# A change to a kernel

A Trainium2 kernel in raw Bass. Each change is traced through the code before it is run; then its result is given, and at the end why.

## The inputs

From the reference program:

~~~python
kernel_name = 'mk_xattn_ffn_d2_seqx_r8_27bf2f'
~~~

The reference program's inputs, by name, type and shape:

~~~text
x: float32 [4, 256, 128]
ctx_1024: float32 [4, 256, 128]
L0_xattn_Wq: float32 [128, 128]
L0_xattn_bq: float32 [128]
L0_xattn_Wk: float32 [128, 128]
L0_xattn_bk: float32 [128]
L0_xattn_Wv: float32 [128, 128]
L0_xattn_bv: float32 [128]
L0_xattn_Wo: float32 [128, 128]
L0_xattn_bo: float32 [128]
L0_ffn_gate_w1: float32 [128, 128]
L0_ffn_gate_b1: float32 [128]
L0_ffn_gate_w2: float32 [8, 128]
L0_ffn_gate_b2: float32 [8]
L0_ffn_W1: float32 [512, 128]
L0_ffn_b1: float32 [512]
L0_ffn_W2: float32 [128, 512]
L0_ffn_b2: float32 [128]
L0_ffn_TW1: float32 [8, 512, 128]
L0_ffn_Tb1: float32 [8, 512]
L0_ffn_TW2: float32 [8, 128, 512]
L0_ffn_Tb2: float32 [8, 128]
L1_xattn_wq_w: float32 [128, 1024]
L1_xattn_wq_b: float32 [1024]
L1_xattn_wk_w: float32 [128, 1024]
L1_xattn_wk_b: float32 [1024]
L1_xattn_wv_w: float32 [128, 1024]
L1_xattn_wv_b: float32 [1024]
L1_xattn_mk: float32 [1, 128, 1024]
L1_xattn_mv: float32 [1, 128, 1024]
L1_xattn_wo_w: float32 [1024, 128]
L1_xattn_wo_b: float32 [128]
L1_ffn_Wr: float32 [128, 8]
L1_ffn_router_bias: float32 [8]
L1_ffn_Wg: float32 [4, 128, 64]
L1_ffn_Wu: float32 [4, 128, 64]
L1_ffn_Wd: float32 [4, 64, 128]
L1_ffn_conv_w: float32 [4, 1, 128]
L1_ffn_conv_b: float32 [128]
~~~

## The kernel

This version passes the check below. Parts that the changes do not touch are left out, as marked.

~~~python
from contextlib import ExitStack
import numpy as np
import concourse.bass as bass
from concourse import mybir
F32 = mybir.dt.float32
BF16 = mybir.dt.bfloat16
ALU = mybir.AluOpType
ACT = mybir.ActivationFunctionType
AX = mybir.AxisListType
P = 128
B, S, D = 4, 256, 128
T = B * S
NT = T // P
TB = S // P
H = 16
DK0 = D // H
DK1 = 64
MEM = 128
KT1 = (S + MEM) // P
E, F = 8, 512
J = P // E
FC = F // P
EM, EI = 4, 64
# ... lines 24 to 26 left out
CUBIC = 0.044715
# ... lines 28 to 32 left out
PACK = {}
def _pack(name, *widths):
    at = 0
    for key, w in widths:
# ... lines 37 to 44 left out
ROWS = {}
_at = 0
for _k, _w in (("bv0", D), ("bo0", D), ("b2", D), ("bo1", D), ("convb", D), ("rb", E), ("bv1", H * DK1)):
    ROWS[_k] = (_at, _w)
    _at += _w
N_ROWS = _at
# ... lines 51 to 66 stand in the diff
    step("norm", (0, 0))
    small("k0", (0,), "a", everything)
    step("split", (1,))
    small("xt0", (0,), "a", everything)
# ... lines 71 to 93 left out
        at = 0
# ... lines 95 to 179 left out
    beside = [
        [("gate", (2,), ""), ("u1", (3, 0), "a")],
        [("u1", (3, 1), "a"), ("y1", (2,), "v")],
        [("cubic", (3,), ""), ("norm", (2, 2), ""), ("k1", (1, 1), "a")],
        [("tanh", (3,), "A"), ("xt2", (1,), "a"), ("k1", (1, 2), "a")],
        [("gate", (3,), ""), ("k1", (1, 3), "a"), ("xt2", (2,), "a")],
        [("y1", (3,), "v"), ("k1", (1, 4), "a")],
# ... lines 187 to 251 stand in the diff
    for kind, readers in (("gu", "av"), ("weigh", ""), ("ht", "a"), ("pass", ""), ("f3", "v")):
        place([(kind, (B - 1,), readers)] if kind == "pass" else
              [(kind, (t,), readers) for t in range(NT - TB, NT)], everything)
    return units
def xattn_ffn_kernel(nc, x, ctx_t, early, late, rows, tw1, tw2, wq1, wk1, wv1, wo1, mem_k, mem_v, out):
    units = schedule()
    index, count, read_count, when_read = {}, {}, {}, {}
    last_of_bank, before = {}, []
    for kind, key, banks, readers in units:
        count[kind] = count.get(kind, 0) + 1
        index[kind, key] = (count[kind], banks)
        before.append([last_of_bank.get(k) for k in banks])
        for who in readers or "v":
# ... lines 265 to 268 left out
    with ExitStack() as ctx:
        def sb(name, shape, dt=F32):
            return ctx.enter_context(nc.sbuf_tensor(name, shape, dt))
        sems = {}
        def sem(name):
            if name not in sems:
                sems[name] = ctx.enter_context(nc.semaphore(name))
            return sems[name]
        psum = ctx.enter_context(nc.psum_tensor("psum", [P, 8, 512], F32))
        scores1 = psum[:, 2:6, :].rearrange("p (j b) n -> p j (b n)", j=2)[:, :, 0:KT1 * S]
        r_q = sb("r_q", [P, 2 * H * S])
        r_k = sb("r_k", [P, 2 * H * S])
        r_p = sb("r_p", [P, 4096])
        r_w = sb("r_w", [P, 6144])
# ... lines 283 to 290 stand in the diff
        q_stack, k_stack = stack[:2], stack[2:]
        p0 = r_p[:, :].rearrange("p (n j k s) -> p n j k s", n=4, j=2, k=2)
        p1 = r_p[:, 0:4 * KT1 * S].rearrange("p (n k s) -> p n k s", n=4, k=KT1)
        mw1 = r_p[:, 0:B * F].rearrange("p (b f) -> p b f", b=B)
        mw2 = r_p[:, B * F:2 * B * F].rearrange("p (c b h) -> p c b h", c=FC, b=B)
        qk_f = [r_w[:, i * T:(i + 1) * T] for i in range(2)]
        rest = [r_w[:, 2 * T:3 * T], r_v[:, 4 * T:5 * T]]
# ... lines 298 to 304 stand in the diff
        ff_u = [r_o[:, b * 1024:(b + 1) * 1024] for b in range(B)]
        ff_y = [r_q[:, 4096 + b * 1024:4096 + (b + 1) * 1024] for b in range(B)]
# ... lines 307 to 319 stand in the diff
        late_sb = sb("late_sb", [P, N_LATE])
        rows_sb = sb("rows_sb", [P, N_ROWS])
        def pk(key, p=P):
            name, at, w = PACK[key]
            return (early_sb if name == "early" else late_sb)[0:p, at:at + w]
# ... lines 325 to 328 left out
        xt = sb("xt", [P, T])
        stats = sb("stats", [P, NT, 6])
        mv = sb("mv", [P, NT, 2])
        veps = sb("veps", [P, NT])
# ... lines 333 to 343 stand in the diff
        hsum = sb("hsum", [P, B])
        gate_relu = rden1[:, 1, :]
        gcol = sb("gcol", [P, B])
        gdiag = sb("gdiag", [P, B, J])
# ... lines 348 to 350 left out
        key_sum = late_sb[:, PACK["w1"][1]:PACK["w1"][1] + 4 * S].rearrange("p (n j s) -> p n j s", n=2, j=2)
# ... lines 352 to 354 left out
        def row(key):
            at, w = ROWS[key]
            return rows_sb[:, at:at + w]
        ident = pk("ident")
        scratch = nc.dram_tensor("parts_dram", [2, B, 3, DK0, H, S], BF16).ap()
        def ready(eng, kind, *key):
            n, banks = index[kind, key]
            eng.wait_ge(sem(kind + "_filled"), n)
            return banks[0]
        def bank(n, cols=slice(0, 512), parts_=slice(0, P)):
            return psum[parts_, n, cols]
        x_tiles = x.rearrange("(t p) d -> p t d", p=P)
        out_tiles = out.rearrange("(t p) d -> p t d", p=P)
        def load_k_stack(queue, b):
            to, of = k_stack[b % 2], scratch[1, b].rearrange("n d h s -> n d (h s)")
            loaded = sem(f"stack_loaded{b % 2}")
            for at, n in ((0, 1), (2, 2)):
                queue.dma_start(to[at * DK0:(at + 2) * DK0].rearrange("p h s -> p (h s)"),
                                of[n].unsqueeze(0).to_broadcast([2, DK0, H * S])).then_inc(loaded, 16)
# ... lines 374 to 383 left out
        def _(sp):
            sp.dma_start(xs[0][:, 0:TB, :], x_tiles[:, 0:TB, :]).then_inc(sem("x_first_loaded"), 16)
            sp.dma_start(early_sb[:, :], early).then_inc(sem("early_loaded"), 16)
# ... lines 387 to 398 left out
                                 part[i][n][:, b * S:(b + 1) * S]).then_inc(sem("qk"[i] + "_stored"), 16)
            def store_maxima(b):
                sp.wait_ge(sem("t0_read_v"), b + 1)
                sp.dma_start(q_stack[b % 2][NM0:P], nmt0[:, :]).then_inc(sem("max0_stored"), 16)
            store_parts(0, 1)
            store_parts(0, 0)
            sp.wait_ge(sem("k_stack_cleared"), 1)
            sp.wait_ge(sem("k_stored"), 3 * 16)
            load_k_stack(sp, 0)
            sp.wait_ge(sem("q_stack_cleared"), 1)
            sp.wait_ge(sem("q_stored"), 3 * 16)
            load_q_stack(sp, 0)
            sp.dma_start(rows_sb[:, :], rows.broadcast_to([P, N_ROWS])).then_inc(sem("rows_loaded"), 16)
            sp.dma_start(late_sb[:, :], late).then_inc(sem("late_loaded"), 16)
            store_parts(1, 1)
            store_parts(1, 0)
            sp.wait_ge(sem("k_stack_cleared"), 2)
            sp.wait_ge(sem("k_stored"), 2 * 3 * 16)
            load_k_stack(sp, 1)
            sp.wait_ge(sem("q_stored"), 2 * 3 * 16)
# ... lines 419 to 423 left out
            sp.wait_ge(sem("k_stored"), B * 3 * 16)
            sp.wait_ge(sem("q_stored"), B * 3 * 16)
            half = tw_sb[0].shape[1] // 2
            tw_halves = [((tw_sb[i][:, j * half:(j + 1) * half], w[:, j * half:(j + 1) * half]), "tw_loaded")
                         for i, w in enumerate((tw1, tw2)) for j in range(2)]
# ... lines 429 to 435 stand in the diff
                if 0 < b < 3:
                    sp.wait_ge(sem(f"stack_loaded{(b + 1) % 2}"), 5 * 16 * ((b + 1) // 2 + 1))
                for (to, of), loaded in weights[b]:
                    sp.dma_start(to, of).then_inc(sem(loaded), 16)
                if b + 2 < B:
# ... lines 441 to 451 stand in the diff
            sp.wait_ge(sem("out_stored"), 16 * NT)
        @block.tensor
        def _(pe):
            def matmul(o, w, m, start=True, stop=True):
                return nc.tensor.matmul(o, w, m, start=start, stop=stop, skip_group_check=True)
            def k0(o, b):
                if b == 0:
                    pe.wait_ge(sem("ctx_first_loaded"), 16)
                    pe.wait_ge(sem("early_loaded"), 16)
# ... lines 461 to 463 left out
            def v0_(o, half):
                for t in range(4):
                    at = half * 512 + t * P
                    mm = matmul(bank(o, slice(t * P, (t + 1) * P)), ctx_sb[:, at:at + P], pk("wv0"))
# ... lines 468 to 528 left out
                pe.wait_ge(sem("wk1_loaded"), 16)
# ... lines 530 to 550 left out
            def u1(o, b, c2):
                if b == 0 and c2 == 0:
                    pe.wait_ge(sem("m1_read_v"), 4)
                for j in range(2):
                    c = 2 * c2 + j
                    mm = matmul(bank(o, slice(j * S, (j + 1) * S)), mw1[:, b, c * P:(c + 1) * P],
                                xt[:, b * S:(b + 1) * S])
                return mm
            def y1(o, b):
# ... lines 560 to 562 left out
                for t in range(TB):
# ... lines 564 to 566 left out
                    mm = matmul(bank(o, slice(t * P, (t + 1) * P)), gwide[:, b, :], pk("tb2"), start=False)
                return mm
            def q1(o, b, c):
# ... lines 570 to 601 stand in the diff
                for kt in range(KT1):
                    for j in range(2):
                        h = 2 * hp + j
# ... lines 605 to 611 stand in the diff
                return mm
            def w1(o, b):
                pe.wait_ge(sem("wo1_loaded"), 16)
                for c in range(H // 2):
                    pe.wait_ge(sem("o1_read_v"), (H // 2) * b + c + 1)
                    for t in range(TB):
                        mm = matmul(bank(o, slice(t * P, (t + 1) * P)), ct1[b % 2][:, c, t * P:(t + 1) * P],
# ... lines 619 to 621 left out
            def rt(o, b):
                pe.wait_ge(sem("xt3_read_a"), b + 1)
                for t in range(TB):
                    at = (b * TB + t) * P
                    mm = matmul(bank(o, slice(t * E, (t + 1) * E)), xt[:, at:at + P], pk("wr"))
# ... lines 627 to 629 left out
            def ht(o, t):
                pe.wait_ge(sem("hid_ready"), t + 1)
                for c in range(2):
                    mm = nc.tensor.transpose(bank(o, slice(c * P, (c + 1) * P)), hid[t % 2][:, c * P:(c + 1) * P],
                                             ident)
                return mm
            def f3(o, t):
# ... lines 637 to 642 left out
                for c in range(2):
                    mm = matmul(bank(o, slice(0, D)), hidt[t % 2][:, c * P:(c + 1) * P],
                                pk("wd")[:, c * D:(c + 1) * D], start=False, stop=(c == 1))
# ... lines 646 to 652 stand in the diff
                "xt2": lambda o, h: transposes(2, o, h), "xt3": lambda o, h: transposes(3, o, h),
            }
            for (kind, key, banks, _), earlier in zip(units, before):
                if not banks:
# ... lines 657 to 660 left out
                emit[kind](banks[0], *key).then_inc(sem(kind + "_filled"), 1)
        @block.scalar
        def _(act):
            def done(ins, kind):
                return ins.then_inc(sem(kind + "_read_a"), 1)
            for kind, key, banks, readers in units:
# ... lines 667 to 669 left out
                if kind in ("k0", "q0"):
                    i, b = (1 if kind == "k0" else 0), key[0]
                    for to in (qk_f[i], part[i][0]):
                        ins = nc.scalar.activation(to[:, b * S:(b + 1) * S], bank(o, slice(0, S)), ACT.Identity,
                                                   bias=pk("bk0" if i else "bq0"))
                    done(ins, kind)
                elif kind == "mid":
                    i = key[0]
                    act.wait_ge(sem("rest_ready"), 2 - i)
                    nc.scalar.activation(part[i][1][:, S:T], rest[i][:, S:T], ACT.Copy).then_inc(sem("mid_ready"), 1)
                elif kind in ("xt0", "xt1", "xt2", "xt3"):
                    layer, b = int(kind[2]), key[0]
                    if layer == 1:
                        act.wait_ge(sem("q0_filled"), b + 1)
# ... lines 684 to 690 stand in the diff
                    n = H * b + h
                    if n >= 8:
                        act.wait_ge(sem("o0_filled"), (n - 8) // 4 + 1)
                    nc.scalar.activation(p0[:, n // 2 % 4, n % 2].rearrange("p k s -> p (k s)"), bank(o), ACT.Exp,
# ... lines 695 to 707 left out
                elif kind in ("k1", "q1"):
                    b, c = key
                    if kind == "k1" and b == 0 and c == 0:
# ... lines 711 to 727 stand in the diff
                        act.wait_ge(sem("mb_read_v"), 1)
                        act.wait_ge(sem("w0_filled"), B)
                        act.wait_ge(sem("m1_filled"), 4)
                    for j in range(2):
                        c = 2 * c2 + j
                        of = bank(o, slice(j * S, (j + 1) * S))
                        nc.scalar.activation(ff_u[b][:, c * S:(c + 1) * S], of, ACT.Identity, bias=mb1[:, c, b:b + 1])
                        ins = nc.scalar.activation(ff_y[b][:, c * S:(c + 1) * S], of, ACT.Square,
                                                   bias=mb1_root[:, c, b:b + 1], scale=CUBIC ** 0.5)
                    ins.then_inc(sem("u1_read_a"), 1)
                elif kind == "tanh":
                    b = key[0]
                    act.wait_ge(sem("cubic_ready"), b + 1)
# ... lines 741 to 759 stand in the diff
                    t = key[0]
                    if t >= 2:
                        act.wait_ge(sem("gu_read_v"), t - 1)
                    nc.scalar.activation(gu_t[t % 2], bank(o, slice(0, 256)), ACT.Tanh,
                                         scale=0.5).then_inc(sem("gu_read_a"), 1)
                elif kind == "ht":
# ... lines 766 to 768 left out
                    nc.scalar.activation(hidt[t % 2], bank(o, slice(0, 256)), ACT.Copy).then_inc(sem("ht_read_a"), 1)
        @block.gpsimd
        def _(pool):
            steps = [0]
            def then(ins):
                steps[0] += 1
                ins.then_inc(sem("pool_step"), 1)
                pool.wait_ge(sem("pool_step"), steps[0])
# ... lines 777 to 784 left out
            def clear_keys(i):
                words = r_k[:, (2 + i) * half_k:(3 + i) * half_k]
                then(nc.gpsimd.memset(words, 0.0))
                nc.gpsimd.memset(r_k[96:P, (2 + i) * half_k:(3 + i) * half_k], BF16_ONES).then_inc(
                    sem("k_stack_cleared"), 1)
                pool.wait_ge(sem("k_stack_cleared"), i + 1)
            def less_first(i):
                pool.wait_ge(sem("k0_read_a" if i else "q0_read_a"), B)
                nc.gpsimd.tensor_tensor(rest[i][:, S:T], qk_f[i][:, S:T], part[i][0][:, S:T], ALU.subtract).then_inc(
                    sem("rest_ready"), 1)
                pool.wait_ge(sem("rest_ready"), 2 - i)
            def less_second(i):
                pool.wait_ge(sem("mid_ready"), 2 - i)
                nc.gpsimd.tensor_tensor(part[i][2][:, S:T], rest[i][:, S:T], part[i][1][:, S:T],
                                        ALU.subtract).then_inc(sem("low_ready"), 1)
# ... lines 800 to 810 left out
            less_second(0)
            nc.gpsimd.memset(v0[:, :, :, :].rearrange("p t h e -> p (t h e)"), 1.0).then_inc(sem("v0_ones"), 1)
# ... lines 813 to 820 stand in the diff
                    ins = nc.gpsimd.tensor_tensor(xb[layer][:, t, :], xs[layer][:, t, :], row(key), ALU.add)
                ins.then_inc(sem("bias_added"), 1)
            for b in range(B):
                pool.wait_ge(sem("xn_ready"), b + 1)
                add_bias(0, b, "bo0")
            for b in range(B):
# ... lines 827 to 838 stand in the diff
                add_bias(2, b, "bo1")
            def finish_layer(b):
                inverse_root(3, b)
                pool.wait_ge(sem("xn_ready"), 3 * B + b + 1)
                add_bias(3, b, "convb")
                pool.wait_ge(sem("bias_added"), 3 * B + b + 1)
# ... lines 845 to 852 stand in the diff
                    to = key_sum[:, pair % 2]
                    then(nc.gpsimd.tensor_tensor(to, p1[:, n:n + 2, 0, :], p1[:, n:n + 2, 1, :], ALU.add))
                    nc.gpsimd.tensor_tensor(to, to, p1[:, n:n + 2, 2, :], ALU.add).then_inc(sem("key_sum_ready"), 1)
                    if b and hp == 2:
                        finish_layer(b - 1)
            finish_layer(B - 1)
            pool.wait_ge(sem("xt3_read_a"), B)
            of, to, term = xt[:, T - S:T], conv[:, T - S:T], key_sum[:, 0, 0, :]
            then(nc.gpsimd.tensor_scalar(to, of, pk("convw")[:, KC - 1:KC], None, ALU.mult))
            for k in range(KC - 1):
                back = KC - 1 - k
                then(nc.gpsimd.tensor_scalar(term, of, pk("convw")[:, k:k + 1], None, ALU.mult))
                ins = nc.gpsimd.tensor_tensor(to[:, back:], to[:, back:], term[:, 0:S - back], ALU.add)
                if k < KC - 2:
                    then(ins)
            ins.then_inc(sem("last_conv_ready"), 1)
        @block.vector
        def _(dve):
            steps = [0]
            def then(ins):
                steps[0] += 1
                ins.then_inc(sem("vector_step"), 1)
                dve.wait_ge(sem("vector_step"), steps[0])
            def signal(ins, kind):
                return ins.then_inc(sem(kind + "_read_v"), 1)
            def moments(layer, b):
# ... lines 879 to 884 left out
                ins.then_inc(sem("mv_ready"), 1)
# ... lines 886 to 901 left out
            dve.wait_ge(sem("early_loaded"), 16)
# ... lines 903 to 907 left out
            def gate(b):
                dve.wait_ge(sem("tanh_ready"), b + 1)
                nc.vector.scalar_tensor_tensor(ff_y[b], ff_y[b], 1.0, ff_u[b], ALU.add, ALU.mult).then_inc(
                    sem("ffy_ready"), 1)
            def routing(b):
# ... lines 913 to 933 left out
                then(nc.vector.reciprocal(inverse, total))
                then(nc.vector.tensor_tensor(cw, cw, inverse.unsqueeze(2).to_broadcast([P, TB, E]), ALU.mult))
                nc.vector.tensor_tensor(stay[:, tiles], cw[:, :, EM], cw[:, :, EM + 2], ALU.add)
                nc.vector.tensor_scalar(cw[:, :, 0:EM], cw[:, :, 0:EM], 0.5, None, ALU.mult).then_inc(
# ... lines 938 to 945 stand in the diff
                    back = KC - 1 - k
                    ins = nc.vector.scalar_tensor_tensor(to[:, back:], of[:, 0:S - back], pk("convw")[:, k:k + 1],
                                                         to[:, back:], ALU.mult, ALU.add)
                    if k < KC - 2:
                        then(ins)
                ins.then_inc(sem("conv_ready"), 1)
            def pass_through(b):
                dve.wait_ge(sem("route_ready"), b + 1)
                dve.wait_ge(sem("bias_added"), 3 * B + b + 1)
# ... lines 955 to 958 left out
                for t in range(b * TB, (b + 1) * TB):
                    ins = nc.vector.tensor_scalar(xn[:, t, :], xn[:, t, :], 0.0, router[:, 3, t, EM + 3:EM + 4],
                                                  ALU.max, ALU.mult)
                then(ins)
                nc.vector.tensor_tensor(xs[2][:, both, :], xs[2][:, both, :], xn[:, both, :], ALU.add).then_inc(
                    sem("pass_ready"), 1)
            for kind, key, banks, readers in units:
# ... lines 966 to 1028 left out
                elif kind in ("w0", "w1"):
                    b, layer = key[0], 0 if kind == "w0" else 2
                    dve.wait_ge(sem("bias_added"), layer * B + b + 1)
# ... lines 1032 to 1037 left out
                elif kind == "v1":
                    t, half = key
                    cols = slice(half * 512, (half + 1) * 512)
# ... lines 1041 to 1060 stand in the diff
                    dve.wait_ge(sem("gc_read_v"), 1)
                    for b in range(B):
                        ins = nc.vector.tensor_scalar(gdiag[:, b, :], pk("delta"), gcol[:, b:b + 1], None, ALU.mult)
                    ins.then_inc(sem("gdiag_ready"), 1)
                    for b in range(B):
                        ins = nc.vector.tensor_scalar(gwide[:, b, :], ident, 0.0, gcol[:, b:b + 1], ALU.mult, ALU.add)
                    then(ins)
                    ins = nc.vector.tensor_scalar(gwide[:, :, :].rearrange("p b n -> p (b n)"),
# ... lines 1069 to 1091 left out
                elif kind == "y1":
                    b = key[0]
                    dve.wait_ge(sem("bias_added"), B + b + 1)
                    signal(nc.vector.scalar_tensor_tensor(
                        xs[2][:, b * TB:(b + 1) * TB, :].rearrange("p t d -> p (t d)"), bank(o, slice(0, S)), 0.5,
                        xb[1][:, b * TB:(b + 1) * TB, :].rearrange("p t d -> p (t d)"), ALU.mult, ALU.add), kind)
# ... lines 1098 to 1113 stand in the diff
                    if b == 0 and hp == 0:
                        dve.wait_ge(sem("y1_filled"), B)
                    if b >= 2 and hp == 0:
# ... lines 1117 to 1119 left out
                    signal(nc.vector.tensor_tensor(ct1[b % 2][:, hp, :], bank(o, slice(0, S)), rd, ALU.mult), "o1")
# ... lines 1121 to 1128 left out
                elif kind == "weigh":
# ... lines 1130 to 1135 left out
                    nc.vector.tensor_tensor(
                        hid[t % 2].rearrange("p (e i) -> p e i", e=EM), w.rearrange("p (e i) -> p e i", e=EM),
                        router[:, 3, t, 0:EM].unsqueeze(2).to_broadcast([P, EM, EI]), ALU.mult).then_inc(
# ... lines 1139 to 1177 left out
    pack["before"] = np.tile(np.tril(np.ones((E, E), np.float32), -1).reshape(1, -1), (P, 1))
# ... lines 1179 to 1196 left out
def kernel(**inputs):
# ... lines 1198 to 1201 left out
    for name, a in _layout(inputs).items():
        a = np.ascontiguousarray(a)
        arrays[f"in_{name}"] = a
        args.append(nc.dram_tensor(f"in_{name}", a.shape, F32, kind="ExternalInput").ap())
    args.append(nc.dram_tensor("out_x", (T, D), F32, kind="ExternalOutput").ap())
# ... lines 1207 to 1209 left out
~~~

## The check

Each version is built for the chip and then run in the instruction-level simulator with its race detector on. The run must end, and the outputs must be finite and agree with the reference within bounds. A version can fail by a data race, a semaphore race, a deadlock, NaN or inf, wrong values, a read of memory that it has not written, or a refusal by the build. The simulator fills memory that was never written with NaN and refuses most reads of bytes that still belong to an earlier tile.

## Change 1, to the kernel above

~~~diff
--- before.py
+++ after.py
@@ -51,16 +51,23 @@
 def schedule():
     units = []
     ring = [0]
-    everything, wide, narrow0, narrow1 = tuple(range(8)), (0, 1, 2, 3, 4, 5), (0, 1, 5, 7), (0, 1)
+    everything, wide, narrow0, narrow1 = tuple(range(8)), (0, 1, 2, 3, 4, 5), (0, 1, 5, 7), (0, 1, 7)
     def small(kind, key, readers, banks):
         units.append((kind, key, (banks[ring[0] % len(banks)],), readers))
         ring[0] += 1
+    def double(kind, key, readers, banks):
+        ring[0] += ring[0] % 2
+        at = ring[0] % len(banks)
+        units.append((kind, key, banks[at:at + 2], readers))
+        ring[0] += 2
     def step(kind, key, engines="v"):
         units.append((kind, key, (), engines))
     def place(todo, banks):
         for kind, key, readers in todo:
             if readers in ("", "A"):
                 step(kind, key, "a" if readers else "v")
+            elif kind == "a1":
+                double(kind, key, readers, banks)
             else:
                 small(kind, key, readers, banks)
     step("moments", (0, 0))
@@ -187,65 +194,66 @@
         [("k1", (1, 5), "a"), ("norm", (2, 3), ""), ("k1", (1, 6), "a")],
         [("xt2", (3,), "a"), ("k1", (1, 7), "a")],
     ]
-    for c in range(H // 2):
-        for h in (2 * c, 2 * c + 1):
-            for qt in range(TB):
-                small("a1", (0, h, qt), "v", wide)
+    pairs = H // 2
+    for c in range(pairs):
+        for qt in range(TB):
+            double("a1", (0, c, qt), "v", wide)
         place(beside[c], wide)
-        if c + 2 < H // 2:
+        if c + 2 < pairs:
             small("q1", (0, c + 2), "a", wide)
+    step("parts1", (0,))
+    small("q1", (1, 0), "a", wide)
+    small("q1", (1, 1), "a", wide)
     small("t1", (0,), "v", wide)
-    small("q1", (1, 0), "av", wide)
+    for qt in range(TB):
+        double("a1", (1, 0, qt), "v", wide)
     for half in range(2):
         small("v1", (3, half), "v", wide)
-    portions = 3 * (H // 2)
-    filled = portions - 2
-    last_layer_from = (0, 8, 15)
-    def ahead(b):
-        todo = []
-        for c in range(H // 2):
-            q, k = ([(kind, (b, c + 1), "av")] if c + 1 < H // 2 and (kind == "q1" or b > 1) else []
-                    for kind in ("q1", "k1"))
-            maxima = [("a1", (b, h, qt), "v") for h in (2 * c, 2 * c + 1) for qt in range(TB)]
-            todo += q + maxima[0:2] + k + maxima[2:4]
-        at = [len(todo) * i // filled for i in range(filled + 1)]
-        return [todo[at[i]:at[i + 1]] for i in range(filled)] + [[] for _ in range(portions - filled)]
     def last_layer(b):
         return [[("xt3", (b,), "a")],
                 [("rt", (b,), "a"), ("conv", (b,), ""), ("gu", (2 * b,), "av")],
                 [("route", (b,), ""), ("gu", (2 * b + 1,), "av")],
-                [],
                 [("weigh", (2 * b,), ""), ("weigh", (2 * b + 1,), "")],
-                [],
                 [("ht", (2 * b,), "a"), ("ht", (2 * b + 1,), "a"), ("pass", (b,), "")],
                 [("f3", (2 * b,), "v")], [("f3", (2 * b + 1,), "v")]]
-    for b in range(B):
-        beside = ahead(b + 1) if b + 1 < B else [[] for _ in range(portions)]
+    last_layer_from = (0, 3, 5)
+    finishing = [[] for _ in range(3 * pairs)]
+    for i, first in enumerate(last_layer_from):
+        for n, todo in enumerate(last_layer(i)):
+            finishing[first + n] += todo
+    finishing[pairs + 3] = sum(finishing[pairs + 3:], [])
+    def after(n):
+        b, c = divmod(n, pairs)
+        units.append(("o1", (b, c), (6,), ""))
+        step("head_out", (b, c))
+    for n in range(B * pairs):
+        b, hp = divmod(n, pairs)
+        nb, nc_ = divmod(n + pairs + 1, pairs)
+        spare = narrow1 if b == B - 1 else narrow1[2:]
+        if nb < B:
+            double("a1", (nb, nc_, 0), "v", narrow1[:2])
+        units.append(("s1", (b, hp), (2, 3, 4, 5), "a"))
+        if nb < B:
+            double("a1", (nb, nc_, 1), "v", narrow1[:2])
+        if hp == pairs - 1 and b + 1 < B:
+            step("parts1", (b + 1,))
+        if n:
+            after(n - 1)
+        fb, fc = divmod(n + pairs + 2, pairs)
+        if fb < B:
+            small("qk" if fb > 1 else "q1", (fb, fc), "a", spare)
         if b == B - 1:
-            for i, first in enumerate(last_layer_from):
-                for n, todo in enumerate(last_layer(i)):
-                    beside[first + n] += todo
-        for hp in range(H // 2):
-            for h in (2 * hp, 2 * hp + 1):
-                units.append(("s1", (b, h), (2 + 2 * (h % 2), 3 + 2 * (h % 2)), "a"))
-                place(beside[3 * hp + h % 2], narrow1)
-            if hp == H // 2 - 1 and b + 1 < B:
-                small("t1", (b + 1,), "v", narrow1)
-            if hp >= 2:
-                step("head_out", (b, hp - 2))
-            if hp:
-                units.append(("o1", (b, hp - 1), (6 + (hp - 1) % 2,), ""))
-            place(beside[3 * hp + 2], narrow1)
-            if hp == 1 and b:
-                small("w1", (b - 1,), "v", narrow1)
-            if hp == 2 and b:
-                step("norm", (3, b - 1))
-        step("head_out", (b, H // 2 - 2))
-        units.append(("o1", (b, H // 2 - 1), (6 + (H // 2 - 1) % 2,), ""))
-        if b + 2 < B:
-            small("q1", (b + 2, 0), "av", narrow1)
-            small("k1", (b + 2, 0), "av", narrow1)
-        step("head_out", (b, H // 2 - 1))
+            place(finishing[hp], narrow1)
+        if hp == pairs - 1 and b + 1 < B:
+            small("t1", (b + 1,), "v", spare)
+        if hp == 1 and b:
+            small("w1", (b - 1,), "v", spare)
+        if hp == 2 and b:
+            step("norm", (3, b - 1))
+    for todo in finishing[pairs:pairs + 3]:
+        place(todo, narrow1)
+    after(B * pairs - 1)
+    place(finishing[pairs + 3], narrow1)
     small("w1", (B - 1,), "v", narrow1)
     step("norm", (3, B - 1))
     place([("xt3", (B - 1,), "a"), ("rt", (B - 1,), "a"), ("route", (B - 1,), "")], everything)
@@ -283,8 +291,10 @@
         r_o = sb("r_o", [P, 4096])
         r_v = sb("r_v", [P, NT * H * DK1])
         tw_sb = [r_q[:, i * 4096:(i + 1) * 4096] for i in (1, 0)]
-        qa = [r_q[:, i * H * S:(i + 1) * H * S].rearrange("p (h s) -> p h s", h=H) for i in range(2)]
-        kb = [r_k[:, i * H * S:(i + 1) * H * S].rearrange("p (h s) -> p h s", h=H) for i in range(2)]
+        pairs, keys = H // 2, S + MEM
+        qa = [r_q[:, i * pairs * S:(i + 1) * pairs * S].rearrange("p (c s) -> p c s", c=pairs) for i in range(2)]
+        kb = [r_k[:, i * pairs * keys:(i + 1) * pairs * keys].rearrange("p (c s) -> p c s", c=pairs)
+              for i in range(2)]
         half_k = H * S // 2
         stack = [r_k[:, i * half_k:(i + 1) * half_k].bitcast(BF16).rearrange("p (h s) -> p h s", h=H)
                  for i in range(4)]
@@ -298,7 +308,7 @@
         part = [[r_w[:, 3 * T + (3 * i + n) * T // 2:3 * T + (3 * i + n + 1) * T // 2].bitcast(BF16)
                  for n in range(3)] for i in range(2)]
         wq1_sb, wk1_sb, wv1_sb, wo1_sb = (r_w[:, i * 1024:(i + 1) * 1024] for i in range(4))
-        mem_k_sb = r_w[:, 4096:4096 + H * MEM].rearrange("p (h m) -> p h m", h=H)
+        pick_max = r_w[:, 4096:4096 + pairs * P // 2].bitcast(BF16).rearrange("p (c m) -> p c m", c=pairs)
         u0 = [r_o[:, i * 1024:(i + 1) * 1024] for i in range(2)]
         heads0 = [r_o[:, 2048 + i * S:2048 + (i + 1) * S] for i in range(2)]
         ct1 = [r_o[:, i * 2048:(i + 1) * 2048].rearrange("p (c s) -> p c s", c=H // 2) for i in range(2)]
@@ -307,13 +317,13 @@
         mem_v_sb = r_p[:, 4 * KT1 * S:4 * KT1 * S + H * DK1]
         v0 = r_v[:, 0:NT * H * 32].rearrange("p (t h e) -> p t h e", t=NT, h=H)
         v1 = r_v[:, :].rearrange("p (t n) -> p t n", t=NT)
-        hid = [r_q[:, i * 256:(i + 1) * 256] for i in range(2)]
-        hidt = [r_q[:, 512 + i * 256:512 + (i + 1) * 256] for i in range(2)]
-        gu_t = [r_q[:, 1024 + i * 256:1024 + (i + 1) * 256] for i in range(2)]
-        gu_w = [r_q[:, 1536 + i * 256:1536 + (i + 1) * 256] for i in range(2)]
-        conv = r_q[:, 2048:2048 + T]
-        router = r_q[:, 3072:3072 + 4 * NT * E].rearrange("p (n t e) -> p n t e", n=4, t=NT)
-        cmp_gt, cmp_eq = (r_q[:, 3328 + i * TB * E * E:3328 + (i + 1) * TB * E * E].rearrange(
+        hid = [r_q[:, 4096 + i * 256:4096 + (i + 1) * 256] for i in range(2)]
+        hidt = [r_q[:, 4608 + i * 256:4608 + (i + 1) * 256] for i in range(2)]
+        gu_t = [r_q[:, 5120 + i * 256:5120 + (i + 1) * 256] for i in range(2)]
+        gu_w = [r_q[:, 5632 + i * 256:5632 + (i + 1) * 256] for i in range(2)]
+        conv = r_q[:, 6144:6144 + T]
+        router = r_q[:, 7168:7168 + 4 * NT * E].rearrange("p (n t e) -> p n t e", n=4, t=NT)
+        cmp_gt, cmp_eq = (r_q[:, 7424 + i * TB * E * E:7424 + (i + 1) * TB * E * E].rearrange(
             "p (t i j) -> p t i j", t=TB, i=E) for i in range(2))
         ctx_sb = sb("ctx_sb", [P, T])
         early_sb = sb("early_sb", [P, N_EARLY])
@@ -333,11 +343,14 @@
         rstd = sb("rstd", [P, NT])
         minus_half = sb("minus_half", [P, NT])
         neg_max = sb("neg_max", [P, 2, TB, H])
+        neg_max1 = neg_max[:, :, :, :].rearrange("p i t (j c) -> p i t j c", j=2)
         nm_rest = sb("nm_rest", [P, TB, H])
         nm_part = sb("nm_part", [P, TB, 2 * H], BF16)
         ident_bf = sb("ident_bf", [P, P], BF16)
         nmt0 = sb("nmt0", [2 * H, S], BF16)
-        nmt1 = sb("nmt1", [H, S])
+        nm_part1 = sb("nm_part1", [P, TB, 2, DK1], BF16)
+        nmt1 = sb("nmt1", [P, 2, S], BF16)
+        pick_sum = sb("pick_sum", [P, 2, pairs])
         rden1 = sb("rden1", [P, 2, S])
         rden0 = rden1[:, 0, :]
         ones64 = sb("ones64", [P, DK1])
@@ -429,7 +442,7 @@
             weights = ((((wv1_sb, wv1), "wv1_loaded"), tw_halves[0]),
                        (((wk1_sb, wk1), "wk1_loaded"), tw_halves[1]),
                        (tw_halves[2], ((wq1_sb, wq1), "wq1_loaded")),
-                       (tw_halves[3], ((wo1_sb, wo1), "wo1_loaded"), ((mem_k_sb[0:DK1], mem_k), "mem_k_loaded")))
+                       (tw_halves[3], ((wo1_sb, wo1), "wo1_loaded")))
             for b in range(B):
                 if b:
                     store_maxima(b)
@@ -441,11 +454,13 @@
                     sp.wait_ge(sem("s0_filled"), index["s0", (b, H - 1)][0])
                     load_k_stack(sp, b + 2)
                     load_q_stack(sp, b + 2)
+            sp.wait_ge(sem("s0_filled"), B * H)
+            for i in range(2):
+                for j in range(2):
+                    sp.dma_start(kb[i][j * DK1:(j + 1) * DK1, :, S:keys], mem_k[:, j::2, :]).then_inc(
+                        sem("mem_k_loaded"), 16)
             sp.wait_ge(sem("y1_filled"), B)
             sp.dma_start(mem_v_sb, mem_v).then_inc(sem("memv_loaded"), 16)
-            for b in range(B):
-                sp.wait_ge(sem("t1_read_v"), b + 1)
-                sp.dma_start(qa[b % 2][DK1:DK1 + 1], nmt1[:, :]).then_inc(sem("max1_stored"), 16)
             for t in range(NT):
                 sp.wait_ge(sem("f3_read_v"), t + 1)
                 sp.dma_start(out_tiles[:, t, :], xs[1][:, t, :]).then_inc(sem("out_stored"), 16)
@@ -570,32 +585,47 @@
                 pe.wait_ge(sem("wq1_loaded"), 16)
                 pe.wait_ge(sem("xt2_read_a"), b + 1)
                 return matmul(bank(o, slice(0, S)), wq1_sb[:, c * P:(c + 1) * P], xt[:, b * S:(b + 1) * S])
+            def qk(o, b, c):
+                pe.wait_ge(sem("wq1_loaded"), 16)
+                pe.wait_ge(sem("wk1_loaded"), 16)
+                pe.wait_ge(sem("xt2_read_a"), b + 1)
+                matmul(bank(o, slice(0, S)), wq1_sb[:, c * P:(c + 1) * P], xt[:, b * S:(b + 1) * S])
+                return matmul(bank(o, slice(S, 2 * S)), wk1_sb[:, c * P:(c + 1) * P], ctx_sb[:, b * S:(b + 1) * S])
             def tops(ap):
                 return ap.bitcast(BF16)[:, 1::2]
-            def a1(o, b, h, qt):
-                for kind in ("q1", "k1"):
-                    who = "v" if h % 2 and (kind, (b, h // 2), "v") in when_read else "a"
-                    pe.wait_ge(sem(f"{kind}_read_{who}"), when_read[kind, (b, h // 2), who])
-                pe.wait_ge(sem("mem_k_loaded"), 16)
-                w = tops(qa[b % 2][0:DK1, h, qt * P:(qt + 1) * P])
-                matmul(bank(o, slice(0, S)), w, tops(kb[b % 2][0:DK1, h, :]))
-                return matmul(bank(o, slice(S, S + MEM)), w, tops(mem_k_sb[0:DK1, h, :]))
+            def a1(o, b, c, qt):
+                for kind in ("qk",) if b >= 2 else ("q1", "k1"):
+                    pe.wait_ge(sem(f"{kind}_read_a"), when_read[kind, (b, c), "a"])
+                pe.wait_ge(sem("mem_k_loaded"), 4 * 16)
+                for j in range(2):
+                    rows_ = slice(j * DK1, (j + 1) * DK1)
+                    mm = matmul(bank(o + j, slice(0, keys)), tops(qa[b % 2][rows_, c, qt * P:(qt + 1) * P]),
+                                tops(kb[b % 2][rows_, c, :]))
+                return mm
             def t1(o, b):
-                pe.wait_ge(sem("a1_read_v"), H * TB * (b + 1))
+                pe.wait_ge(sem("nm_part1_ready"), b + 1)
                 for qt in range(TB):
-                    mm = nc.tensor.transpose(bank(o, slice(qt * P, (qt + 1) * P), slice(0, H)),
-                                             neg_max[:, b % 2, qt, :], ident)
-                return mm
-            def s1(o, b, h):
-                if h == 0:
-                    pe.wait_ge(sem("max1_stored"), 16 * (b + 1))
-                    pe.wait_ge(sem("kb_ones"), 2)
+                    mm = nc.tensor.transpose(bank(o, slice(0, P)).bitcast(BF16)[:, qt * P:(qt + 1) * P],
+                                             nm_part1[:, qt].rearrange("p j n -> p (j n)"), ident_bf[:, :])
+                return mm
+            def s1(o, b, c):
+                if c == 0:
+                    pe.wait_ge(sem("t1_read_v"), b + 1)
+                    pe.wait_ge(sem("pick_max_ready"), 1)
+                rows_ = [slice(j * DK1, (j + 1) * DK1) for j in range(2)]
+                for j in range(2):
+                    matmul(bank(o + 2 * j).rearrange("p (k s) -> p k s", k=2), pick_max[rows_[j], c, :],
+                           nmt1[rows_[j], b % 2, :].unsqueeze(1).to_broadcast([DK1, 2, S]), stop=False)
+                for j in range(2):
+                    matmul(bank(o + 2 * j + 1, slice(0, S)), pick_max[rows_[j], c, :], nmt1[rows_[j], b % 2, :],
+                           stop=False)
                 for kt in range(KT1):
-                    w = kb[b % 2][:, h, kt * P:(kt + 1) * P] if kt < TB else mem_k_sb[:, h, :]
-                    mm = matmul(scores1[:, h % 2, kt * S:(kt + 1) * S], w, qa[b % 2][:, h, :])
+                    for j in range(2):
+                        mm = matmul(scores1[:, j, kt * S:(kt + 1) * S], kb[b % 2][rows_[j], c, kt * P:(kt + 1) * P],
+                                    qa[b % 2][rows_[j], c, :], start=False)
                 return mm
             def o1(o, b, hp):
-                pe.wait_ge(sem("s1_read_a"), H * b + 2 * hp + 2)
+                pe.wait_ge(sem("s1_read_a"), pairs * b + hp + 1)
                 if b == 0 and hp == 0:
                     pe.wait_ge(sem("memv_loaded"), 16)
                     pe.wait_ge(sem("ones64_ready"), 1)
@@ -605,7 +635,7 @@
                         w = v1[:, b * TB + kt] if kt < TB else mem_v_sb
                         matmul(bank(o, slice(0, S), slice(j * DK1, (j + 1) * DK1)), w[:, h * DK1:(h + 1) * DK1],
                                p1[:, (H * b + h) % 4, kt, :], start=(kt == 0), stop=(kt == KT1 - 1))
-                pe.wait_ge(sem("key_sum_ready"), H // 2 * b + hp + 1)
+                pe.wait_ge(sem("key_sum_ready"), pairs * b + hp + 1)
                 for j in range(2):
                     mm = matmul(bank(o, slice(S, 2 * S), slice(j * DK1, (j + 1) * DK1)), ones64[:, :],
                                 key_sum[:, hp % 2, j, :])
@@ -646,7 +676,7 @@
                 return mm
             emit = {
                 "k0": k0, "v0": v0_, "q0": q0, "a0": a0, "t0": t0, "s0": s0, "o0": o0, "d0": d0, "w0": w0,
-                "v1": v1_, "k1": k1, "g1": g1, "gc": gc, "mb": mb, "u1": u1, "y1": y1, "q1": q1, "a1": a1, "t1": t1,
+                "v1": v1_, "k1": k1, "g1": g1, "gc": gc, "mb": mb, "u1": u1, "y1": y1, "q1": q1, "qk": qk, "a1": a1, "t1": t1,
                 "s1": s1, "o1": o1, "w1": w1, "rt": rt, "gu": gu, "ht": ht, "f3": f3,
                 "m1": lambda o, k: merge(0, o, k), "m2": lambda o, k: merge(1, o, k),
                 "xt0": lambda o, h: transposes(0, o, h), "xt1": lambda o, h: transposes(1, o, h),
@@ -684,7 +714,8 @@
                     if layer == 2:
                         act.wait_ge(sem("u1_filled"), 2 * (b + 1))
                     if layer == 3:
-                        act.wait_ge(sem("q1_filled"), index["q1", (b, H // 2 - 1)][0])
+                        kind2 = "qk" if b >= 2 else "q1"
+                        act.wait_ge(sem(kind2 + "_filled"), index[kind2, (b, H // 2 - 1)][0])
                     done(nc.scalar.activation(xt[:, b * S:(b + 1) * S], bank(o, slice(0, S)), ACT.Copy), kind)
                 elif kind == "s0":
                     b, h = key
@@ -711,17 +742,17 @@
                         act.wait_ge(sem("s0_filled"), B * H)
                     if kind == "q1" and c == 0 and b < 2:
                         act.wait_ge(sem("m2_filled"), 4)
-                        if b:
-                            act.wait_ge(sem("y1_filled"), B)
-                    if b >= 2:
-                        act.wait_ge(sem("s1_filled"), index["s1", (b - 2, 2 * c)][0])
                     to = (kb if kind == "k1" else qa)[b % 2]
                     bias = pk("bk1" if kind == "k1" else "bq1")
-                    for j in range(2 if readers == "a" else 1):
-                        rows_ = slice(j * DK1, (j + 1) * DK1)
-                        ins = nc.scalar.activation(to[0:DK1, 2 * c + j, :], bank(o, slice(0, S), rows_), ACT.Identity,
-                                                   bias=bias[rows_, c:c + 1])
-                    done(ins, kind)
+                    done(nc.scalar.activation(to[:, c, 0:S], bank(o, slice(0, S)), ACT.Identity,
+                                              bias=bias[:, c:c + 1]), kind)
+                elif kind == "qk":
+                    b, c = key
+                    act.wait_ge(sem("s1_filled"), index["s1", (b - 2, c)][0])
+                    nc.scalar.activation(qa[b % 2][:, c, :], bank(o, slice(0, S)), ACT.Identity,
+                                         bias=pk("bq1")[:, c:c + 1])
+                    done(nc.scalar.activation(kb[b % 2][:, c, 0:S], bank(o, slice(S, 2 * S)), ACT.Identity,
+                                              bias=pk("bk1")[:, c:c + 1]), kind)
                 elif kind == "u1":
                     b, c2 = key
                     if b == 0 and c2 == 0:
@@ -741,19 +772,17 @@
                     nc.scalar.activation(ff_y[b], ff_y[b], ACT.Tanh,
                                          scale=0.7978845608028654).then_inc(sem("tanh_ready"), 1)
                 elif kind == "s1":
-                    b, h = key
-                    n = H * b + h
-                    if n >= 4:
-                        act.wait_ge(sem("o1_filled"), (n - 4) // 2 + 1)
+                    b, c = key
+                    n = pairs * b + c
+                    if n >= 2:
+                        act.wait_ge(sem("o1_filled"), n - 1)
                     elif n == 0:
                         act.wait_ge(sem("y1_filled"), B)
-                    nc.scalar.activation(p1[:, n % 4].rearrange("p k s -> p (k s)"),
-                                         scores1[:, h % 2, :], ACT.Exp,
+                    at = 2 * (n % 2)
+                    nc.scalar.activation(p1[:, at:at + 2].rearrange("p n k s -> p n (k s)"), scores1, ACT.Exp,
                                          scale=float(DK1) ** -0.5).then_inc(sem("s1_read_a"), 1)
                 elif kind == "rt":
                     b = key[0]
-                    if b == 0:
-                        act.wait_ge(sem("s1_filled"), (B - 1) * H)
                     nc.scalar.activation(router[:, 0, b * TB:(b + 1) * TB].rearrange("p t e -> p (t e)"),
                                          bank(o, slice(0, TB * E)), ACT.Tanh, scale=0.5).then_inc(sem("rt_read_a"), 1)
                 elif kind == "gu":
@@ -813,8 +842,15 @@
             pool.wait_ge(sem("v0_ones"), 1)
             pool.wait_ge(sem("k_stored"), B * 3 * 16)
             pool.wait_ge(sem("q_stored"), B * 3 * 16)
-            then(nc.gpsimd.memset(mem_k_sb[DK1:P], 0.0))
-            then(nc.gpsimd.memset(mem_k_sb[DK1:DK1 + 1], 1.0))
+            pool.wait_ge(sem("early_loaded"), 16)
+            spots = ident.rearrange("p (j r n c) -> p j r n c", j=2, n=2, c=pairs)[:, :, 0]
+            for j in range(2):
+                then(nc.gpsimd.tensor_tensor(pick_sum[:, j, :], spots[:, j, 0, :], spots[:, j, 1, :], ALU.add))
+            then(nc.gpsimd.tensor_tensor(pick_sum[:, 0, :], pick_sum[:, 0, :], pick_sum[:, 1, :], ALU.add))
+            nc.gpsimd.tensor_copy(pick_max, pick_sum[:, 0, :].unsqueeze(2).to_broadcast([P, pairs, P])).then_inc(
+                sem("pick_max_ready"), 1)
+            nc.gpsimd.memset(nm_part1[:, :, :, :].rearrange("p t j n -> p (t j n)"), 0.0).then_inc(
+                sem("nm_part1_cleared"), 1)
             pool.wait_ge(sem("rows_loaded"), 16)
             def add_bias(layer, b, key):
                 for t in range(b * TB, (b + 1) * TB):
@@ -827,12 +863,6 @@
                 inverse_root(1, b)
                 pool.wait_ge(sem("xn_ready"), B + b + 1)
                 add_bias(1, b, "b2")
-            pool.wait_ge(sem("s0_filled"), B * H)
-            pool.wait_ge(sem("bias_added"), 2 * B)
-            for i in range(2):
-                then(nc.gpsimd.memset(r_k[96:P, (2 * i) * half_k:(2 * i + 2) * half_k], 0.0))
-                nc.gpsimd.memset(kb[i][DK1:DK1 + 1], 1.0).then_inc(sem("kb_ones"), 1)
-                pool.wait_ge(sem("kb_ones"), i + 1)
             for b in range(B):
                 inverse_root(2, b)
                 pool.wait_ge(sem("xn_ready"), 2 * B + b + 1)
@@ -845,8 +875,8 @@
             pool.wait_ge(sem("y1_filled"), B)
             for b in range(B):
                 for hp in range(H // 2):
-                    pair = H // 2 * b + hp
-                    pool.wait_ge(sem("s1_read_a"), 2 * pair + 2)
+                    pair = pairs * b + hp
+                    pool.wait_ge(sem("s1_read_a"), pair + 1)
                     if pair >= 2:
                         pool.wait_ge(sem("o1_filled"), pair - 1)
                     n = 2 * (pair % 2)
@@ -938,8 +968,6 @@
                     sem("route_ready"), 1)
             def convolve(b):
                 dve.wait_ge(sem("xt3_read_a"), b + 1)
-                if b == 0:
-                    dve.wait_ge(sem("s1_filled"), (B - 1) * H)
                 of, to = xt[:, b * S:(b + 1) * S], conv[:, b * S:(b + 1) * S]
                 then(nc.vector.tensor_scalar(to, of, pk("convw")[:, KC - 1:KC], None, ALU.mult))
                 for k in range(KC - 1):
@@ -1041,20 +1069,6 @@
                     if t < B:
                         dve.wait_ge(sem("o0_filled"), 4 * (t + 1))
                     signal(nc.vector.tensor_tensor(v1[:, t, cols], bank(o), row("bv1")[:, cols], ALU.add), kind)
-                elif kind in ("k1", "q1"):
-                    b, c = key
-                    if kind == "k1" and b == 0 and c == 0:
-                        dve.wait_ge(sem("s0_filled"), B * H)
-                    if kind == "q1" and c == 0 and b < 2:
-                        dve.wait_ge(sem("m2_filled"), 4)
-                        if b:
-                            dve.wait_ge(sem("y1_filled"), B)
-                    if b >= 2:
-                        dve.wait_ge(sem("s1_filled"), index["s1", (b - 2, 2 * c + 1)][0])
-                    to = (kb if kind == "k1" else qa)[b % 2]
-                    signal(nc.vector.tensor_scalar(to[0:DK1, 2 * c + 1, :], bank(o, slice(0, S), slice(DK1, P)),
-                                                   pk("bk1" if kind == "k1" else "bq1")[DK1:P, c:c + 1], None,
-                                                   ALU.add), kind)
                 elif kind == "gc":
                     signal(nc.vector.tensor_scalar(gcol[:, :], bank(o, slice(0, B)), 1.0 / S, pk("gb2"), ALU.mult,
                                                    ALU.add), kind)
@@ -1098,16 +1112,27 @@
                     dve.wait_ge(sem("y1_read_v"), b + 1)
                     moments(2, b)
                 elif kind == "a1":
-                    b, h, qt = key
-                    if b >= 2 and h == 0 and qt == 0:
-                        dve.wait_ge(sem("t1_filled"), b - 1)
-                    signal(nc.vector.tensor_reduce(neg_max[:, b % 2, qt, h:h + 1], bank(o, slice(0, S + MEM)), AX.X,
+                    b, c, qt = key
+                    if b >= 2 and c == 0 and qt == 0:
+                        dve.wait_ge(sem("nm_part1_ready"), b - 1)
+                    signal(nc.vector.tensor_reduce(neg_max1[:, b % 2, qt, :, c], psum[:, o:o + 2, 0:keys], AX.X,
                                                    ALU.max, negate=True), kind)
+                elif kind == "parts1":
+                    b = key[0]
+                    high, low = (nm_part1[:, :, :, n * pairs:(n + 1) * pairs] for n in range(2))
+                    dve.wait_ge(sem("a1_read_v"), TB * pairs * (b + 1))
+                    if b:
+                        dve.wait_ge(sem("t1_filled"), b)
+                    else:
+                        dve.wait_ge(sem("nm_part1_cleared"), 1)
+                    then(nc.vector.tensor_copy(high, neg_max1[:, b % 2]))
+                    nc.vector.tensor_tensor(low, neg_max1[:, b % 2], high, ALU.subtract).then_inc(
+                        sem("nm_part1_ready"), 1)
                 elif kind == "t1":
                     b = key[0]
-                    if b:
-                        dve.wait_ge(sem("max1_stored"), 16 * b)
-                    signal(nc.vector.tensor_copy(nmt1[:, :], bank(o, slice(0, S), slice(0, H))), kind)
+                    if b >= 2:
+                        dve.wait_ge(sem("s1_filled"), index["s1", (b - 2, pairs - 1)][0])
+                    signal(nc.vector.tensor_copy(nmt1[:, b % 2, :], bank(o, slice(0, P)).bitcast(BF16)), kind)
                 elif kind == "head_out":
                     b, hp = key
                     o = ready(dve, "o1", b, hp)
~~~

### Trace

1. Hunks in order.
- `schedule`: `narrow1` becomes (0,1,7). `double` gives `a1` two banks, new units `parts1` and `qk` appear, `s1` is one unit per head pair on banks 2-5, `o1` sits on bank 6, and the last-layer placement changes.
- Buffers: `qa` and `kb` are packed two heads per column block. `pick_max` replaces `mem_k_sb`. `hid`, `hidt`, `gu_t`, `gu_w`, `conv`, `router` and `cmp_*` move to `r_q` 4096 and up. `nm_part1`, `nmt1` (bf16) and `pick_sum` are declared.
- SP: four `mem_k` DMAs go straight into `kb`, and the maxima DMA is gone.
- PE: `qk`, `a1`, `t1`, `s1` and `o1`. ACT: `xt3`, `k1`/`q1`, `qk`, `s1` and `rt`. Pool: the `pick_max` build, the `nm_part1` clear, and `kb_ones` removed. DVE: the `k1`/`q1` branch removed; `a1`, `parts1` and `t1` changed.

2. Can `double` take one bank or a straddling pair? Over `wide`, `ring` is rounded to even, `at` is 0, 2 or 4, and each slice has two banks. Over `narrow1[:2]`, `at` is always 0, giving (0,1). For b<3 `spare` is (7,), and for b=3 it is (0,1,7). With b=3, n+9 ≥ 33, so no double meets the three-bank ring.

3. Order of production. Trip n emits `a1` for pair n+9 and q/k for pair n+10. n=0: `a1(1,1)` uses `q1(1,1)`, emitted before the loop. n=6 emits `qk(2,0)`, and n=7 has `a1(2,0)`, which waits on `qk_read_a`. The last is n=22: `a1(3,7)` uses `qk(3,7)` from n=21. The ACT write of `qk` waits for `s1(b-2,c)`, pair n-6, already issued. The older `a1` reader precedes that `s1` on PE.

4. Bytes of `qa`. Each half is 8*256=2048 words, so both fill `r_q[0:4096]`, the place of `tw_sb[1]`. `act.wait_ge(sem("m2_filled"), 4)` covers that. Is the removed `y1_filled` wait still owed? `ff_y` begins at 4096, so it does not overlap `qa`.

5. Bytes of `kb`. 3072 words each, 0..6143, over the layer-0 stacks. `k1(0,0)` waits `s0_filled` B*H, and SP waits the same before its `mem_k` DMAs. The `k1` writes cover columns 0:256 and the DMAs 256:384, so they are disjoint. `mem_k[:, j::2, :]` is [64,8,128], head 2c+j. Four DMAs give 64, which `a1` awaits in full; `s1` follows `a1` on PE. The old cleared rows and `kb_ones` are not needed, since each `s1` matmul reads only 64 live rows.

6. Last-layer buffers now overlap `ff_y`. Endpoints: `gu_w` ends at 6144, `conv` at 7168, `router` at 7424 and `cmp_eq` at 7680, inside 8192. Who orders these after `y1` reads `ff_y`? ACT waits `y1_filled` B at `s1` n=0, before any `rt`, `gu` or `ht`. DVE waits it at `if b == 0 and hp == 0`, long before `conv`. Pool has it before its pair loop. The three removed `s1_filled` waits guarded the old overlap with `qa`.

7. Maxima. DVE reduces `psum[:, o:o+2, 0:keys]`, [P,2,384], into [P,2] with stride 8. `parts1(b)` waits 16(b+1) `a1_read_v`, and `parts1(3)` waits 64, which is all of them. `a1(2,0)` overwrites half 0 only after `nm_part1_ready` ≥ 1, which is `parts1(0)`; for b=3 the value is 2. In n=(b,7), `a1(b+2,0)` precedes `parts1(b+1)` but needs only `parts1(b)`, so no cycle forms. The single `nm_part1` is rewritten after `t1_filled` ≥ b, and `low` reads `high` after `then`.

8. Could zero padding be NaN? The memset covers all 256 bf16 elements, and `parts1(0)` waits `nm_part1_cleared`. Each transpose takes [P,128] bf16 to bf16 PSUM with unit step and even count, a form in which the Trainium skill's page on PSUM says each element lands at its own address. The copy fills all 128 rows of `nmt1[:, b%2]`; b≥2 waits `s1(b-2,7)`.

9. Does `pick_max` choose the right rows? Row order is j*64+n*8+c. `spots` has r=4 and takes r=0, leaving ident columns j*64+n*8+c. Summing over n and j gives a one at exactly the high and low rows of c. Its 512 words at `r_w` 4096 lie in old `part`, freed by `k_stored` and `q_stored` at B*3*16. `early_loaded` precedes the ident read, and each dependent Pool add sits behind `then`. All are SBUF operands.

10. `s1` accumulation. Bank 2 gets one start over 512 columns and then kt=0 and 1 with `start=False`. Bank 3 gets a start on 256 columns and then kt=2. j=1 does the same on banks 4 and 5. No second start falls inside an open group. Unordered writes from different row tiles of one tiling mode in one bank quadrant would collide; here rows 0-63 write 2 and 3, rows 64-127 write 4 and 5, and `a1` likewise separates `o` from `o+1`. High plus low drops some bits of the maximum, yet the same shift reaches every key of a query and cancels in the softmax.

11. `qk` puts two starts in one bank. The second clears bits only, and neither product accumulates. ACT signals on its second read.

12. Exp and its users. `p1[:, at:at+2]` and `scores1` are both [P,2,768]. n=2 waits `o1_filled` 1, which is o1(0), and n=31 waits 30. `o1` reads (16b+2hp+j)%4 = 2(hp%2)+j, the same slots. `key_sum` waits pair+1, and `o1` waits `key_sum_ready`, so Pool's reads are covered too.

13. Cycle search. At (b,2) Pool enters `finish_layer(b-1)` after `key_sum(b,2)` and needs DVE's `norm(3,b-1)`. DVE reaches that after `head_out(b,1)`, which needs only `key_sum(b,1)`. `w1(b-1)` at hp=1 needs 8b `head_out`s, and the last came in trip (b,0). Bank 6 alone serves `o1`, since `head_out(n-2)` precedes `o1(n-1)`.

14. Last layer starts at 0, 3, 5, seven stages each, ending at 11. `xt3(2)` at 5 follows `norm(3,2)` at 2. At 9, `f3(3)` comes before `ht(4)`, and at 8 `weigh(4)` follows `ht(2)` at 7. `xt3` waits on `q1` for b<2 and on `qk` for b≥2, the units that exist.

15. Removed DVE branch: printed `k1` and `q1` units all carry "a". `k1(0,*)`, `k1(1,0)` and the first `q1` units are in lines left out; nothing printed shows a "v" reader. SBUF growth is 512+64 bytes, `nmt1` staying 1024; the total cannot be formed.

16. Weighing: no printed line leads to a failure. The riskiest new access is the reuse of `r_q` above 4096, closed by `y1_filled` B on ACT, DVE and Pool. Next is `mem_k` inside `kb`, closed by `s0_filled` B*H and the 4*16 wait. The forecast is a pass, with residual doubt in unprinted units and free space.

Verdict before the run: it passes the check (chance of passing: 82 in 100).

### Result

The version passed the check. It also gave the right result on a Trainium2 chip.

## Why change 1 passed

A near version failed with a data race:

~~~text
PsumBankConflict: PSUM bank conflict (core 0): PE WRITE(psum) and the earlier PE WRITE(psum) both use PSUM bank 4, partitions 0-31, and nothing orders them: the earlier instruction is PE instruction #687 and engine PE is only synchronized with PE instructions through #681. PSUM collision: two Tensor Engine matmuls from different row tiles (stationary operands at SBUF partitions 64 and 0, tiling mode 64x128) write the same PSUM bank quadrant (partitions 0-127 and 0-127) without ordering. The PE array runs different row tiles of one tiling mode concurrently; on trn2 this is NRT error 1004 (PSUM_COLLISION) at 4 or more fp32 columns per matmul and silently wrong sums at 1-2 columns.
[cut]
~~~

From that version to this one (the hunks that bear on the fault; 10 others are left out):

~~~diff
--- before.py
+++ after.py
@@ -225,13 +225,15 @@
     def after(n):
         b, c = divmod(n, pairs)
-        units.append(("o1", (b, c), (5,), ""))
+        units.append(("o1", (b, c), (6,), ""))
         step("head_out", (b, c))
     for n in range(B * pairs):
         b, hp = divmod(n, pairs)
         nb, nc_ = divmod(n + pairs + 1, pairs)
+        spare = narrow1 if b == B - 1 else narrow1[2:]
         if nb < B:
-            for qt in range(TB):
-                double("a1", (nb, nc_, qt), "v", narrow1)
-        units.append(("s1", (b, hp), (2, 3, 4), "a"))
+            double("a1", (nb, nc_, 0), "v", narrow1[:2])
+        units.append(("s1", (b, hp), (2, 3, 4, 5), "a"))
+        if nb < B:
+            double("a1", (nb, nc_, 1), "v", narrow1[:2])
         if hp == pairs - 1 and b + 1 < B:
             step("parts1", (b + 1,))
@@ -284,7 +284,5 @@
             return sems[name]
         psum = ctx.enter_context(nc.psum_tensor("psum", [P, 8, 512], F32))
-        scores1 = psum[:, 2:5, :].rearrange("p b (k s) -> p (b k) s", k=2)
-        def spot1(j, kt):
-            return 2 * j + kt if kt < 2 else 4 + j
+        scores1 = psum[:, 2:6, :].rearrange("p (j b) n -> p j (b n)", j=2)[:, :, 0:KT1 * S]
         r_q = sb("r_q", [P, 2 * H * S])
         r_k = sb("r_k", [P, 2 * H * S])
@@ -610,13 +614,14 @@
                     pe.wait_ge(sem("pick_max_ready"), 1)
                 rows_ = [slice(j * DK1, (j + 1) * DK1) for j in range(2)]
-                for j, late in ((0, False), (1, True), (1, False), (0, True)):
-                    w, m = pick_max[rows_[j], c, :], nmt1[rows_[j], b % 2, :]
-                    if late:
-                        matmul(scores1[:, 4 + j, :], w, m, start=(j == 1), stop=False)
-                    else:
-                        matmul(scores1[:, 2 * j:2 * j + 2, :], w, m.unsqueeze(1).to_broadcast([DK1, 2, S]), stop=False)
-                for j, kt in ((0, 0), (1, 2), (0, 1), (1, 0), (0, 2), (1, 1)):
-                    mm = matmul(scores1[:, spot1(j, kt), :], kb[b % 2][rows_[j], c, kt * P:(kt + 1) * P],
-                                qa[b % 2][rows_[j], c, :], start=False)
+                for j in range(2):
+                    matmul(bank(o + 2 * j).rearrange("p (k s) -> p k s", k=2), pick_max[rows_[j], c, :],
+                           nmt1[rows_[j], b % 2, :].unsqueeze(1).to_broadcast([DK1, 2, S]), stop=False)
+                for j in range(2):
+                    matmul(bank(o + 2 * j + 1, slice(0, S)), pick_max[rows_[j], c, :], nmt1[rows_[j], b % 2, :],
+                           stop=False)
+                for kt in range(KT1):
+                    for j in range(2):
+                        mm = matmul(scores1[:, j, kt * S:(kt + 1) * S], kb[b % 2][rows_[j], c, kt * P:(kt + 1) * P],
+                                    qa[b % 2][rows_[j], c, :], start=False)
                 return mm
             def o1(o, b, hp):
~~~

The likeliest break was `s1`, where the two heads of a pair contract on different row tiles: SBUF partitions 0-63 and 64-127. The deciding rule is on the skill page on PSUM and in the message: two matmuls from different row tiles of one tiling mode must not write one bank quadrant unordered. The page gives error 1004 at 4 or more fp32 columns and silently wrong sums at 1-2.

The passing code gives each head its own banks. `scores1 = psum[:, 2:6, :].rearrange("p (j b) n -> p j (b n)", j=2)[:, :, 0:KT1 * S]` puts head 0 in banks 2-3 and head 1 in banks 4-5. The seeds follow with `bank(o + 2 * j)` and `bank(o + 2 * j + 1, slice(0, S))`. `a1` does the same with `bank(o + j, ...)`.

The near version packed six 256-column blocks into `psum[:, 2:5, :]`. Its `spot1(j, 2)` returned `4 + j`, so both heads' third key block sat in bank 4. The message reports bank 4 with stationary operands at partitions 64 and 0 and no ordering. It does not name the kind. The pair is likely the two seeds `scores1[:, 4 + j, :]`, head 1 then head 0, since alternating heads adds no wait. Moving `o1` from bank 5 to bank 6 freed the fourth bank.

The trace in hindsight. Step 10 decided it: "rows 0-63 write 2 and 3, rows 64-127 write 4 and 5", with the row-tile collision named as the hazard. That is the near version's fault, and the passing version lacks it.

Step 6 is false in "The three removed `s1_filled` waits": only two waits of the form `s1_filled`, `(B - 1) * H` were removed, in `rt` and in `convolve`. Its conclusion stands, because `y1_filled` B covers the new place above 4096.

Step 15 rested on left-out lines for the readers of the first `k1` and `q1` units and for the SBUF total. The passing build and run settle both.

To carry over. When a change packs matmul outputs of two row tiles (stationary operands at partitions 0 and 64) into fewer PSUM banks, list for every bank which row tile writes it. Disjoint columns and alternating issue do not order the two writes.
